# A change to a kernel

A Trainium2 kernel in Tile. Each change is traced through the code before it is run; then its result is given, and at the end why.

## The inputs

The reference program's inputs, by name, type and shape:

~~~text
L0_attn_hidden_states: float32 [16, 512, 256]
L0_attn_W_in: float32 [256, 1024]
L0_attn_conv_w: float32 [4, 512]
L0_attn_conv_b: float32 [512]
L0_attn_W_x: float32 [512, 48]
L0_attn_W_dt: float32 [16, 512]
L0_attn_b_dt: float32 [512]
L0_attn_A_log: float32 [512, 16]
L0_attn_D: float32 [512]
L0_attn_W_out: float32 [512, 256]
L0_ffn_w_gate: float32 [704, 256]
L0_ffn_w_up: float32 [704, 256]
L0_ffn_w_down: float32 [256, 704]
L1_attn_Wq: float32 [256, 256]
L1_attn_bq: float32 [256]
L1_attn_Wk: float32 [256, 256]
L1_attn_bk: float32 [256]
L1_attn_Wv: float32 [256, 256]
L1_attn_bv: float32 [256]
L1_attn_Wo: float32 [256, 256]
L1_attn_bo: float32 [256]
L1_ffn_base_w: float32 [256, 256]
L1_ffn_base_b: float32 [256]
L1_ffn_lora_A: float32 [256, 8]
L1_ffn_lora_B: float32 [8, 8, 256]
L1_ffn_router_w: float32 [8, 256]
L1_ffn_router_b: float32 [8]
~~~

## The kernel

This version passes the check below. Parts that the changes do not touch are left out, as marked.

~~~python
from contextlib import ExitStack
import concourse.bass as bass
import concourse.tile as tile
from concourse import mybir
from concourse._compat import with_exitstack
from concourse.masks import make_identity
F32 = mybir.dt.float32
BF16 = mybir.dt.bfloat16
AF = mybir.ActivationFunctionType
ALU = mybir.AluOpType
AX = mybir.AxisListType
PSUM = bass.MemoryType.PSUM
P = 128
NB, SEQ, D = 16, 512, 256
NC4 = SEQ // P
KD = D // P
DFF = 704
KF = 6
BLK = 16
DI = 512
NDC = DI // P
NS = 16
DTR = 16
DCONV = 4
NH, HD = 16, 16
NE, NR = 8, 8
NX = NE * NR + 1
EPS = 1e-5
MASKED = -1e30
# ... lines 30 to 61 left out
):
    nc = tc.nc
    const = ctx.enter_context(tc.tile_pool(name="const", bufs=1))
    lnp = ctx.enter_context(tc.tile_pool(name="ln", bufs=2))
    ident = const.tile([P, P], F32, name="ident")
    make_identity(nc, ident)
    ones = const.tile([1, P], F32, name="ones")
    nc.gpsimd.memset(ones, 1.0)
    eps = const.tile([P, 1], F32, name="eps")
    nc.gpsimd.memset(eps, EPS)
    xs = []
    for b in range(NB):
        xb = const.tile([P, NC4, D], F32, name=f"x{b}", tag=f"x{b}")
        xs.append(xb)
    def load_x(b):
        nc.sync.dma_start(out=xs[b], in_=hidden[b].rearrange("(c p) d -> p c d", p=P))
    def store_x(b):
        nc.sync.dma_start(out=out[b].rearrange("(c p) d -> p c d", p=P), in_=xs[b])
    def layernorm(b):
        x = xs[b]
        st = lnp.tile([P, NC4, 6], F32, name="st", tag="st")
        mv = lnp.tile([P, NC4, 2], F32, name="mv", tag="mv")
# ... lines 84 to 86 left out
        sd = lnp.tile([P, NC4], F32, name="sd", tag="sd")
        nc.scalar.activation(sd, mv[:, :, 1], AF.Sqrt, bias=eps)
        rs = lnp.tile([P, NC4], F32, name="rs", tag="rs")
        nc.vector.reciprocal(rs, sd)
        xh = lnp.tile([P, NC4, D], F32, name="xh", tag="xh")
        for c in range(NC4):
# ... lines 93 to 95 left out
            )
        return xh
    def transpose_seq(xh, dst, psum_pool, tag):
        for k in range(KD):
            pt = psum_pool.tile([P, SEQ], F32, name="pt", tag=tag)
            for c in range(NC4):
                nc.tensor.transpose(
                    pt[:, c * P : (c + 1) * P], xh[:, c, k * P : (k + 1) * P], ident
                )
            nc.scalar.copy(dst[:, k, :], pt)
    BIG = float(2 ** 22)
    def quantise(pool, src, dst, n):
# ... lines 108 to 110 left out
        ns = pool.tile([P, nb], F32, name="ns", tag="q_ns")
        nc.vector.tensor_reduce(
            ns, s3, axis=AX.X, op=ALU.max, apply_absolute_value=True
        )
        nc.vector.tensor_scalar(ns, ns, -1.0 / 6.0, -1e-12, op0=ALU.mult, op1=ALU.min)
        ri = pool.tile([P, nb], F32, name="ri", tag="q_ri")
        nc.vector.reciprocal(ri, ns)
        nc.vector.tensor_scalar(ri, ri, 2.0 ** -24 - 1.0, None, op0=ALU.mult)
        v = pool.tile([P, n], F32, name="v", tag="q_v")
# ... lines 120 to 123 left out
        c = pool.tile([P, n], F32, name="c", tag="q_c")
# ... lines 125 to 131 left out
    def ffn_weights(wpool):
        wgT = wpool.tile([P, KD, DFF], F32, name="wgT")
        wuT = wpool.tile([P, KD, DFF], F32, name="wuT")
        wdT = wpool.tile([P, KF, D], F32, name="wdT")
        with tc.tile_pool(name="wq", bufs=1) as wq, tc.tile_pool(
            name="wq_ps", bufs=2, space=PSUM
        ) as wps:
            nfull = DFF // P
            rest = DFF - nfull * P
            for src, dst in ((w_gate, wgT), (w_up, wuT)):
                raw = wq.tile([P, KF, D], F32, name="raw", tag="raw", bufs=2)
# ... lines 143 to 148 left out
                q = wq.tile([P, KF, D], F32, name="q", tag="q", bufs=2)
# ... lines 150 to 154 left out
                for k in range(KD):
                    for c0, c1 in ((0, 4), (4, KF)):
                        pt = wps.tile([P, 4, P], F32, name="pt", tag="pt")
                        for c in range(c0, c1):
                            nc.tensor.transpose(
                                pt[:, c - c0, :], q[:, c, k * P : (k + 1) * P], ident
                            )
# ... lines 162 to 166 left out
            raw = wq.tile([P, KD, DFF], F32, name="rawd", tag="raw", bufs=2)
            nc.sync.dma_start(out=raw, in_=w_down.rearrange("(c p) k -> p c k", p=P))
            q = wq.tile([P, KD, DFF], F32, name="qd", tag="q", bufs=2)
# ... lines 170 to 174 left out
            for f in range(KF):
                fw = min(P, DFF - f * P)
                pt = wps.tile([P, 4, P], F32, name="pt", tag="pt")
                for c in range(KD):
                    nc.tensor.transpose(
                        pt[:fw, c, :], q[:, c, f * P : f * P + fw], ident
                    )
                nc.scalar.copy(
                    wdT[:fw, f, :].rearrange("p (c m) -> p c m", c=KD), pt[:fw, :KD, :]
                )
        return wgT, wuT, wdT
    def ffn_phase(weights, first):
        wgT, wuT, wdT = weights
        HF = DFF // 2
        with tc.tile_pool(name="f", bufs=2) as fp, tc.tile_pool(
            name="f_ps", bufs=2, space=PSUM
        ) as ps:
            xTs, hs, hqs = {}, {}, {}
            def make_x(b):
                xh = layernorm(b)
                xq = fp.tile([P, NC4, D], F32, name="xq", tag="xq")
                yield from quantise(
                    fp, xh.rearrange("p c d -> p (c d)"),
                    xq.rearrange("p c d -> p (c d)"), NC4 * D,
                )
                yield
                xT = fp.tile([P, KD, SEQ], F32, name="xT", tag="xT")
                transpose_seq(xq, xT, ps, "tr")
                xTs[b] = xT
            def make_h(b, pair, j):
                xT, h = xTs[b], hs[b, pair]
                c = pair * 2 + j
                for half in range(2):
                    cols = slice(half * HF, (half + 1) * HF)
                    g = ps.tile([P, HF], F32, name="g", tag="g")
                    u = ps.tile([P, HF], F32, name="u", tag="u")
                    for dst, w in ((g, wgT), (u, wuT)):
                        for k in range(KD):
                            nc.tensor.matmul(
                                dst, lhsT=xT[:, k, c * P : (c + 1) * P],
                                rhs=w[:, k, cols], start=(k == 0), stop=(k == KD - 1),
                            )
                    sl = fp.tile([P, HF], F32, name="sl", tag="sl", bufs=3)
                    nc.scalar.activation(sl, g, AF.Silu)
                    nc.vector.tensor_tensor(h[:, j, cols], sl, u, op=ALU.mult)
            def quantise_h(b, pair):
                h = hs.pop((b, pair))
                hq = fp.tile([P, 2, DFF], F32, name="hq", tag="hq")
                hqs[b, pair] = hq
                yield from quantise(
                    fp, h.rearrange("p c f -> p (c f)"),
                    hq.rearrange("p c f -> p (c f)"), 2 * DFF,
                )
            def make_o(b, pair, j):
                hq = hqs[b, pair]
                c = pair * 2 + j
                hT = fp.tile([P, KF, P], F32, name="hT", tag="hT")
                for f0, f1 in ((0, 4), (4, KF)):
                    pt = ps.tile([P, 4, P], F32, name="pt", tag="tr")
                    for f in range(f0, f1):
                        fw = min(P, DFF - f * P)
                        nc.tensor.transpose(
                            pt[:fw, f - f0, :], hq[:, j, f * P : f * P + fw], ident
                        )
# ... lines 239 to 243 left out
                o = ps.tile([P, D], F32, name="o", tag="o")
                for f in range(KF):
                    fw = min(P, DFF - f * P)
                    nc.tensor.matmul(
                        o, lhsT=hT[:fw, f, :], rhs=wdT[:fw, f, :],
                        start=(f == 0), stop=(f == KF - 1),
# ... lines 250 to 257 left out
            for _ in make_x(0):
                pass
            units = [(b, pair) for b in range(NB) for pair in range(2)]
            ahead = iter(())
            for n in range(len(units) + 2):
                H = units[n] if n < len(units) else None
                Q = units[n - 1] if 0 <= n - 1 < len(units) else None
                O = units[n - 2] if n >= 2 else None
                if H and H[1] == 0:
                    if first and H[0] + 3 < NB:
                        load_x(H[0] + 3)
                    ahead = make_x(H[0] + 1) if H[0] + 1 < NB else iter(())
                quant = quantise_h(*Q) if Q else iter(())
                if H:
                    hs[H] = fp.tile([P, 2, DFF], F32, name="h", tag="h")
# ... lines 273 to 280 left out
                if O:
                    make_o(*O, 1)
                    del hqs[O]
                next(ahead, None)
    def mamba_phase():
        with tc.tile_pool(name="mw", bufs=1) as mw, tc.tile_pool(
            name="m1", bufs=1
        ) as m1, tc.tile_pool(name="m2", bufs=2) as m2, tc.tile_pool(
            name="m_y", bufs=1, space=PSUM
        ) as ps_y, tc.tile_pool(name="m_c", bufs=1, space=PSUM) as ps_c, tc.tile_pool(
            name="m_da", bufs=2, space=PSUM
        ) as ps_da, tc.tile_pool(name="m_ps", bufs=1, space=PSUM) as ps, tc.tile_pool(
            name="m_d", bufs=2, space=bass.MemoryType.DRAM
        ) as md:
            w_in = mw.tile([P, KD, 2 * DI], F32, name="w_in")
            nc.sync.dma_start(out=w_in, in_=W_in.rearrange("(k p) f -> p k f", p=P))
            PW = 80
            w_x = mw.tile([P, NDC, PW], F32, name="w_x")
# ... lines 299 to 305 left out
            w_dt = mw.tile([DTR, DI], F32, name="w_dt")
            nc.sync.dma_start(out=w_dt, in_=W_dt)
            w_out = mw.tile([P, NDC, D], F32, name="w_out")
            nc.sync.dma_start(out=w_out, in_=W_out.rearrange("(c p) f -> p c f", p=P))
            cw = mw.tile([P, NDC, DCONV], F32, name="cw")
            nc.sync.dma_start(out=cw, in_=conv_wT.rearrange("(c p) k -> p c k", p=P))
            a_neg = mw.tile([P, NDC, NS], F32, name="a_neg")
# ... lines 313 to 316 left out
            for name, src in (("cb", conv_b), ("bdt", b_dt), ("dsk", D_skip)):
                t = mw.tile([P, NDC], F32, name=name)
                nc.sync.dma_start(out=t, in_=src.rearrange("(c p) -> p c", p=P))
                vecs[name] = t
            dskd = mw.tile([P, NDC, P], F32, name="dskd")
# ... lines 322 to 326 left out
            def in_proj(xT, f):
                p = ps.tile([P, SEQ], F32, name="p", tag="mm")
                for k in range(KD):
                    nc.tensor.matmul(
                        p, lhsT=w_in[:, k, f * P : (f + 1) * P], rhs=xT[:, k, :],
                        start=(k == 0), stop=(k == KD - 1),
                    )
                return p
            def fetch_b(b, n):
                t = m2.tile([P, SEQ], F32, name="bt", tag="bt", bufs=3)
                nc.sync.dma_start(
                    out=t, in_=state[b][4][n : n + 1, :].to_broadcast([P, SEQ])
                )
                brows[b, n] = t
            def prepare(b):
                xh = layernorm(b)
                yield
                xT = m1.tile([P, KD, SEQ], F32, name="xT", tag="xT", bufs=2)
# ... lines 345 to 347 left out
                u = m1.tile([P, NDC, SEQ], F32, name="u", tag="u")
                for c in range(NDC):
                    xp = m1.tile([P, SEQ + DCONV - 1], F32, name="xp", tag="xp", bufs=2)
                    nc.gpsimd.memset(xp[:, : DCONV - 1], 0.0)
                    p = in_proj(xT, c)
                    nc.scalar.copy(xp[:, DCONV - 1 :], p)
# ... lines 354 to 369 left out
                pp = ps.tile([PW, SEQ], F32, name="pp", tag="mm")
                for c in range(NDC):
                    nc.tensor.matmul(
                        pp, lhsT=w_x[:, c, :], rhs=u[:, c, :],
                        start=(c == 0), stop=(c == NDC - 1),
                    )
                proj = m2.tile([PW, SEQ], F32, name="proj", tag="proj")
                nc.scalar.copy(proj, pp)
                bd = md.tile([NS, SEQ], F32, name="bd", tag="bd")
                nc.sync.dma_start(out=bd, in_=proj[32 : 32 + NS, :])
                yield
                dt = m2.tile([P, NDC, SEQ], F32, name="dt", tag="dt")
                dtu = m2.tile([P, NDC, SEQ], F32, name="dtu", tag="dtu")
                for c in range(NDC):
                    p = ps.tile([P, SEQ], F32, name="p", tag="mm")
                    nc.tensor.matmul(
                        p, lhsT=w_dt[:, c * P : (c + 1) * P], rhs=proj[:DTR, :],
                        start=True, stop=True,
                    )
                    bdt = vecs["bdt"][:, c : c + 1]
# ... lines 390 to 396 left out
                for c in range(NDC):
                    e = dtu[:, c, :]
                    lg = m1.tile([P, SEQ], F32, name="lg", tag="lg", bufs=2)
                    nc.scalar.activation(lg, e, AF.Ln, bias=1.0)
                    w1 = m1.tile([P, SEQ], F32, name="w1", tag="w1", bufs=2)
# ... lines 402 to 406 left out
                    )
                    nc.gpsimd.tensor_tensor(w1, e, w1, op=ALU.subtract)
                    nc.gpsimd.tensor_tensor(lg, lg, w1, op=ALU.add)
                    nc.gpsimd.tensor_tensor(dt[:, c, :], dt[:, c, :], lg, op=ALU.add)
                    nc.gpsimd.tensor_tensor(e, dt[:, c, :], u[:, c, :], op=ALU.mult)
                    if c == 1:
                        yield
                state[b] = (u, proj, dt, dtu, bd)
            zss = {}
            def gate(b):
                xT = xTs.pop(b)
                zs = m1.tile([P, NDC, SEQ], F32, name="zs", tag="zs")
                for c in range(NDC):
                    p = in_proj(xT, NDC + c)
                    nc.scalar.activation(zs[:, c, :], p, AF.Silu)
                zss[b] = zs
            def finish(b, y):
                zs = zss.pop(b)
                del state[b]
                for half in range(2):
                    cs = slice(2 * half, 2 * half + 2)
# ... lines 428 to 430 left out
                for t in range(0, NC4, 2):
                    o = ps.tile([P, 2, D], F32, name="o", tag="mm")
                    for j in range(2):
                        for c in range(NDC):
                            nc.tensor.matmul(
                                o[:, j, :], lhsT=zs[:, c, (t + j) * P : (t + j + 1) * P],
                                rhs=w_out[:, c, :], start=(c == 0), stop=(c == NDC - 1),
# ... lines 438 to 440 left out
            def c_row(b, n):
                proj = state[b][1]
                p = ps_c.tile([P, SEQ], F32, name="cp", tag="cp")
                nc.tensor.matmul(
                    p, lhsT=ident[64 : 64 + NS, 64 + n : 65 + n].to_broadcast([NS, P]),
                    rhs=proj[64 : 64 + NS, :], start=True, stop=True,
                )
                return p
            for _ in prepare(0):
                pass
            for n in range(2):
                fetch_b(0, n)
            for b in range(NB):
                ahead = prepare(b + 1) if b + 1 < NB else iter(())
                u, _, dt, dtu, _ = state[b]
                y = ps_y.tile([P, NDC, SEQ], F32, name="y", tag="y")
                for c in range(NDC):
                    nc.tensor.matmul(
                        y[:, c, :], lhsT=dskd[:, c, :], rhs=u[:, c, :], start=True, stop=False
                    )
                late = None
                def weigh(h, half, n, cp):
                    nc.vector.tensor_tensor(
                        h, h, cp.unsqueeze(1).to_broadcast([P, 2, SEQ]), op=ALU.mult
                    )
                    for j in range(2):
                        nc.tensor.matmul(
                            y[:, 2 * half + j, :], lhsT=ident, rhs=h[:, j, :],
                            start=False, stop=(n == NS - 1),
                        )
                for n in range(NS):
                    if n + 2 < NS:
                        fetch_b(b, n + 2)
                    bs = brows.pop((b, n))
                    cp = None
                    for half in range(2):
                        cs = slice(2 * half, 2 * half + 2)
                        bx = m2.tile([P, 2, SEQ], F32, name="bx", tag="bx")
                        nc.gpsimd.tensor_tensor(
                            bx, dtu[:, cs, :],
                            bs.unsqueeze(1).to_broadcast([P, 2, SEQ]), op=ALU.mult,
                        )
                        h = m2.tile([P, 2, SEQ], F32, name="h", tag="h", bufs=3)
                        for j in range(2):
                            c = 2 * half + j
                            da = ps_da.tile([P, SEQ], F32, name="da", tag="da")
# ... lines 487 to 507 left out
    def lora_weights(wpool):
        wb = wpool.tile([P, KD, D], F32, name="lw_base")
        nc.sync.dma_start(out=wb, in_=base_wT.rearrange("(k p) f -> p k f", p=P))
        wr = wpool.tile([P, KD, NE + NR], F32, name="lw_small")
# ... lines 512 to 517 left out
        lb = wpool.tile([NX, D], F32, name="lw_B")
# ... lines 519 to 523 left out
        br = wpool.tile([1, NE + NR], F32, name="lw_br")
        nc.vector.memset(br, 0.0)
        nc.sync.dma_start(out=br[:, :NE], in_=router_b.unsqueeze(0))
        return wb, wr, lb, br
    def lora_phase(weights, last):
        wb, wr, lb, br = weights
        with tc.tile_pool(name="l", bufs=2) as lp, tc.tile_pool(
            name="l_ps", bufs=2, space=PSUM
        ) as ps:
            def part_g(b):
                xh = layernorm(b)
                xT = lp.tile([P, KD, SEQ], F32, name="xT", tag="xT")
                transpose_seq(xh, xT, ps, "tr")
                sm = ps.tile([P, NC4, NE + NR], F32, name="sm", tag="sm")
                for c in range(NC4):
                    for k in range(KD):
                        nc.tensor.matmul(
                            sm[:, c, :], lhsT=xT[:, k, c * P : (c + 1) * P],
                            rhs=wr[:, k, :], start=(k == 0), stop=False,
                        )
                    nc.tensor.matmul(sm[:, c, :], lhsT=ones, rhs=br, start=False, stop=True)
                s = lp.tile([P, NC4, NE + NR], F32, name="s", tag="s")
                nc.vector.tensor_copy(s, sm)
                lg, mid = s[:, :, :NE], s[:, :, NE:]
                mx = lp.tile([P, NC4], F32, name="mx", tag="mx")
                nc.vector.tensor_reduce(mx, lg, axis=AX.X, op=ALU.max)
                ex = lp.tile([P, NC4, NE], F32, name="ex", tag="ex")
                nc.vector.tensor_tensor(
                    ex, lg, mx.unsqueeze(2).to_broadcast([P, NC4, NE]), op=ALU.subtract
                )
                nc.scalar.activation(ex, ex, AF.Exp)
                nc.vector.tensor_reduce(mx, ex, axis=AX.X, op=ALU.add)
                nc.vector.reciprocal(mx, mx)
                gt = lp.tile([P, NC4, NE], BF16, name="gt", tag="gt")
                nc.vector.tensor_tensor(
                    gt, ex, mx.unsqueeze(2).to_broadcast([P, NC4, NE]), op=ALU.mult
                )
                cb = lp.tile([P, NC4, NX], F32, name="cb", tag="cb")
                nc.gpsimd.memset(cb[:, :, NE * NR :], 1.0)
                for c in range(NC4):
                    nc.vector.tensor_tensor(
# ... lines 565 to 567 left out
                    )
                return xT, cb
            def part_o(b, xT, cb):
                pt = ps.tile([NX, SEQ], F32, name="pt", tag="ct")
                for c in range(NC4):
                    nc.tensor.transpose(
                        pt[:, c * P : (c + 1) * P], cb[:, c, :], ident
                    )
                cT = lp.tile([NX, SEQ], F32, name="cT", tag="cT")
                nc.scalar.copy(cT, pt)
                for c in range(NC4):
                    o = ps.tile([P, D], F32, name="o", tag="o")
                    tok = slice(c * P, (c + 1) * P)
                    for k in range(KD):
                        nc.tensor.matmul(
                            o, lhsT=xT[:, k, tok], rhs=wb[:, k, :], start=(k == 0), stop=False
                        )
                    nc.tensor.matmul(o, lhsT=cT[:, tok], rhs=lb, start=False, stop=True)
                    xc = xs[b][:, c, :]
                    nc.vector.scalar_tensor_tensor(
                        xc, o, 0.5, xc, op0=ALU.mult, op1=ALU.add
                    )
                if last:
                    store_x(b)
            made = part_g(0)
            for b in range(NB):
                cur = made
                if b + 1 < NB:
                    made = part_g(b + 1)
                part_o(b, *cur)
    def attn_phase():
        RS, RM = HD, HD + 1
        NJ = NH // 4
        HV = HD + 1
        VW = NH * HV + 16
        EOFF = (0, 512, 896, 1152)
        EW = 1280
        with tc.tile_pool(name="aw", bufs=1) as aw, tc.tile_pool(
            name="a", bufs=2
        ) as ap, tc.tile_pool(name="a_s", bufs=3, space=PSUM) as ps_s, tc.tile_pool(
            name="a_ps", bufs=2, space=PSUM
        ) as ps:
            wqk = []
            for name, w in (("q", Wq), ("k", Wk)):
                t = aw.tile([P, KD, NH, 32], F32, name=f"w{name}")
                nc.vector.memset(t, 0.0)
                for k in range(KD):
                    nc.sync.dma_start(
                        out=t[:, k, :, :HD],
                        in_=w[k * P : (k + 1) * P, :].rearrange("p (h e) -> p h e", e=HD),
                    )
                wqk.append(t.rearrange("p k h e -> p k (h e)"))
            wvo = []
            for name, w in (("v", Wv), ("o", Wo)):
                t = aw.tile([P, KD, D], F32, name=f"w{name}")
                nc.sync.dma_start(out=t, in_=w.rearrange("(k p) f -> p k f", p=P))
                wvo.append(t)
            bvb = aw.tile([P, D], F32, name="bvb")
            nc.sync.dma_start(out=bvb, in_=bv.unsqueeze(0).to_broadcast([P, D]))
            bob = aw.tile([P, D], F32, name="bob")
            nc.sync.dma_start(out=bob, in_=bo.unsqueeze(0).to_broadcast([P, D]))
            bq_t = aw.tile([P, NJ], F32, name="bq_t")
            nc.vector.memset(bq_t, 0.0)
            bk_t = aw.tile([P, NJ], F32, name="bk_t")
            nc.vector.memset(bk_t, 0.0)
            for bt, bias in ((bq_t, bq), (bk_t, bk)):
                src = bias.rearrange("(j i e) -> i e j", i=4, e=HD)
                for i in range(4):
                    nc.sync.dma_start(out=bt[32 * i : 32 * i + HD, :], in_=src[i])
            nc.vector.tensor_scalar(bq_t, bq_t, 0.25, None, op0=ALU.mult)
            prow = aw.tile([P, 1], F32, name="prow")
            nc.gpsimd.iota(
                prow, pattern=[[0, 1]], base=0, channel_multiplier=1,
                allow_small_or_imprecise_dtypes=True,
            )
            for i in range(1, 4):
                rows = prow[32 * i : 32 * i + 32, :]
                nc.vector.tensor_scalar(rows, rows, -32.0 * i, None, op0=ALU.add)
            is_s = aw.tile([P, 1], F32, name="is_s")
            nc.vector.tensor_scalar(is_s, prow, float(RS), None, op0=ALU.is_equal)
            neg_m = aw.tile([P, 1], F32, name="neg_m")
            nc.vector.tensor_scalar(
                neg_m, prow, float(RM), -1.0, op0=ALU.is_equal, op1=ALU.mult
            )
            nc.vector.tensor_scalar(bq_t, bq_t, is_s, None, op0=ALU.add)
            slope = aw.tile([P, NJ], F32, name="slope")
            for h in range(NH):
                i, j = h % 4, h // 4
                nc.vector.memset(
                    slope[32 * i : 32 * i + 32, j : j + 1], 2.0 ** (-8.0 / NH * (h + 1))
                )
            nc.vector.tensor_scalar(slope, slope, is_s, None, op0=ALU.mult)
            nc.vector.tensor_scalar(bk_t, bk_t, neg_m, None, op0=ALU.add)
            pos = aw.tile([P, SEQ], F32, name="pos")
            nc.gpsimd.iota(
                pos, pattern=[[1, SEQ]], base=0, channel_multiplier=0,
                allow_small_or_imprecise_dtypes=True,
            )
            kadd = aw.tile([P, NJ, SEQ], F32, name="kadd")
            for j in range(NJ):
                nc.vector.tensor_scalar(
                    kadd[:, j, :], pos, slope[:, j : j + 1], bk_t[:, j : j + 1],
                    op0=ALU.mult, op1=ALU.add,
                )
            id16 = aw.tile([P, P], BF16, name="id16")
            nc.vector.tensor_copy(id16, ident)
            mask = aw.tile([P, P], BF16, name="mask")
            nc.vector.memset(mask, 0.0)
            nc.gpsimd.affine_select(
                out=mask, in_=mask, compare_op=ALU.is_ge, fill=MASKED, base=0,
                pattern=[[-1, P]], channel_multiplier=1,
            )
            mask_k = aw.tile([P, P], BF16, name="mask_k")
            nc.vector.memset(mask_k, 0.0)
            nc.gpsimd.affine_select(
                out=mask_k, in_=mask_k, compare_op=ALU.is_ge, fill=MASKED, base=0,
                pattern=[[1, P]], channel_multiplier=-1,
            )
            mxs, vas = [], []
            for r in range(3):
                if r < 2:
                    mx = aw.tile([P, NC4, 4, 32], F32, name=f"mx{r}")
                    nc.gpsimd.memset(mx, 0.0)
                    mxs.append(mx)
                va = aw.tile([P, NC4, VW], F32, name=f"va{r}")
                nc.gpsimd.memset(va, 1.0)
                vas.append(va)
            qs, ks = {}, {}
            def project(b):
                xh = layernorm(b)
                nc.gpsimd.tensor_tensor(
                    xs[b], xs[b], bob.unsqueeze(1).to_broadcast([P, NC4, D]), op=ALU.add
                )
                xT = ap.tile([P, KD, SEQ], F32, name="xT", tag="xT")
                transpose_seq(xh, xT, ps, "mm")
                yield
                for half in range(2):
                    p = ps.tile([P, 2, D], F32, name="p", tag="mm")
                    for c in range(2):
                        t = 2 * half + c
                        for k in range(KD):
                            nc.tensor.matmul(
                                p[:, c, :], lhsT=xT[:, k, t * P : (t + 1) * P],
                                rhs=wvo[0][:, k, :], start=(k == 0), stop=(k == KD - 1),
                            )
                    dst = vas[b % 3][:, 2 * half : 2 * half + 2, : NH * HV]
                    nc.vector.tensor_tensor(
                        dst.rearrange("p c (h e) -> p c h e", e=HV)[:, :, :, :HD],
                        p.rearrange("p c (h e) -> p c h e", e=HD),
                        bvb.rearrange("p (h e) -> p h e", e=HD).unsqueeze(1).to_broadcast(
                            [P, 2, NH, HD]
                        ),
                        op=ALU.add,
                    )
                    yield
                for j in range(NJ):
                    cols = slice(j * P, (j + 1) * P)
                    p = ps.tile([P, SEQ], F32, name="p", tag="mm")
                    for k in range(KD):
                        nc.tensor.matmul(
                            p, lhsT=wqk[0][:, k, cols], rhs=xT[:, k, :],
                            start=(k == 0), stop=(k == KD - 1),
                        )
                    q = ap.tile([P, SEQ], F32, name="q", tag="q", bufs=6)
                    nc.scalar.activation(
                        q, p, AF.Identity, bias=bq_t[:, j : j + 1], scale=0.25
                    )
                    qs[b, j] = q
                    yield
                    p = ps.tile([P, SEQ], F32, name="p", tag="mm")
                    for k in range(KD):
                        nc.tensor.matmul(
                            p, lhsT=wqk[1][:, k, cols], rhs=xT[:, k, :],
                            start=(k == 0), stop=(k == KD - 1),
                        )
                    kk = ap.tile([P, SEQ], F32, name="kk", tag="kk", bufs=6)
                    nc.vector.tensor_tensor(kk, p, kadd[:, j, :], op=ALU.add)
                    ks[b, j] = kk
                    yield
            def peak_step(b, j, part, pair):
                q, k = qs[b, j], ks[b, j]
                mx = mxs[(b * NJ + j) % 2]
                s = ps_s.tile([P, 2, SEQ], F32, name="s", tag="s")
                tiles = (((0, 0), (1, P)), ((2, 0),), ((3, 0),))[part]
                for n, (t, off) in enumerate(tiles):
                    ln = (t + 1) * P
                    for i in range(2):
                        r0 = 32 * (2 * pair + i)
                        nc.tensor.matmul(
                            s[:, i, off : off + ln],
                            lhsT=q[r0 : r0 + HD + 1, t * P : (t + 1) * P],
                            rhs=k[r0 : r0 + HD + 1, :ln],
                            start=(n == 0), stop=False, skip_group_check=True,
                        )
                for i in range(2):
                    for t, off in tiles:
                        nc.tensor.matmul(
                            s[:, i, off + t * P : off + (t + 1) * P], lhsT=id16, rhs=mask,
                            start=False, stop=True, skip_group_check=True,
                        )
                for t, off in tiles:
                    nc.vector.tensor_reduce(
                        mx[:, t, 2 * pair : 2 * pair + 2, RM],
                        s[:, :, off : off + (t + 1) * P], axis=AX.X, op=ALU.max,
                    )
            def peak_rows(b, j):
                mx = mxs[(b * NJ + j) % 2]
                p = ps.tile([P, SEQ], F32, name="p", tag="mm")
                for t in range(NC4):
                    nc.tensor.transpose(
                        p[:, t * P : (t + 1) * P],
                        mx[:, t, :, :].rearrange("p i e -> p (i e)"), ident,
                    )
                q = qs[b, j]
                nc.vector.tensor_tensor(q, q, p, op=ALU.add)
            def weigh_step(b, j, part, pair, eT):
                q, k = qs[b, j], ks[b, j]
                s = ps_s.tile([P, 2, SEQ], F32, name="s", tag="s")
                chunks = ((0,), (1,), (2, 3))[part]
                e0 = EOFF[chunks[0]]
                for n, c in enumerate(chunks):
                    off = EOFF[c] - e0
                    w = SEQ - c * P
                    for i in range(2):
                        r0 = 32 * (2 * pair + i)
                        nc.tensor.matmul(
                            s[:, i, off : off + w],
                            lhsT=k[r0 : r0 + HD + 2, c * P : (c + 1) * P],
                            rhs=q[r0 : r0 + HD + 2, c * P :],
                            start=(n == 0), stop=False, skip_group_check=True,
                        )
                for i in range(2):
                    for c in chunks:
                        off = EOFF[c] - e0
                        nc.tensor.matmul(
                            s[:, i, off : off + P], lhsT=id16, rhs=mask_k,
                            start=False, stop=True, skip_group_check=True,
                        )
                w = 512 if part == 0 else 384
                nc.scalar.activation(
                    eT[:, 2 * pair : 2 * pair + 2, e0 : e0 + w], s[:, :, :w], AF.Exp
                )
            def apply_part(b, j, eT, o, chunks):
                va = vas[b % 3]
                for c in chunks:
                    for i in range(4):
                        h = 4 * j + i
                        nc.tensor.matmul(
                            o[32 * i : 32 * i + 32, c * P :],
                            lhsT=va[:, c, h * HV : h * HV + 32],
                            rhs=eT[:, i, EOFF[c] : EOFF[c] + SEQ - c * P],
                            start=(c == 0), stop=(c == NC4 - 1),
                        )
            def divide(j, o, os):
                oT = ap.tile([P, SEQ], F32, name="oT", tag="oT")
                nc.scalar.copy(oT, o)
                yield
                p = ps.tile([P, NC4, 4, 32], F32, name="p", tag="mm")
                for t in range(NC4):
                    nc.tensor.transpose(
                        p[:, t, :, :].rearrange("p i e -> p (i e)"),
                        oT[:, t * P : (t + 1) * P], ident,
                    )
                ri = ap.tile([P, NC4, 4], F32, name="ri", tag="ri")
                nc.vector.reciprocal(ri, p[:, :, :, HD])
                nc.vector.tensor_tensor(
                    os[:, :, 64 * j : 64 * j + 64].rearrange("p t (i e) -> p t i e", e=HD),
                    p[:, :, :, :HD],
                    ri.unsqueeze(3).to_broadcast([P, NC4, 4, HD]), op=ALU.mult,
                )
                yield
            def close(b, os):
                oT = ap.tile([P, KD, SEQ], F32, name="oTk", tag="oTk", bufs=1)
                for k in range(KD):
                    p = ps.tile([P, SEQ], F32, name="p", tag="mm")
                    for t in range(NC4):
                        nc.tensor.transpose(
                            p[:, t * P : (t + 1) * P], os[:, t, k * P : (k + 1) * P], ident
                        )
                    nc.scalar.copy(oT[:, k, :], p)
                    yield
                for half in range(2):
                    r = ps.tile([P, 2, D], F32, name="r", tag="mm")
                    for c in range(2):
                        t = 2 * half + c
                        for k in range(KD):
                            nc.tensor.matmul(
                                r[:, c, :], lhsT=oT[:, k, t * P : (t + 1) * P],
                                rhs=wvo[1][:, k, :], start=(k == 0), stop=(k == KD - 1),
                            )
                    xc = xs[b][:, 2 * half : 2 * half + 2, :]
                    nc.vector.tensor_tensor(xc, xc, r, op=ALU.add)
                    yield
            units = [(b, j) for b in range(NB) for j in range(NJ)]
            for _ in project(0):
                pass
            ahead = iter(())
            eTs, oss, side = {}, {}, []
            def aside(n):
                for _ in range(n):
                    while side:
                        if next(side[0], side) is side:
                            side.pop(0)
                            continue
                        break
                    else:
                        next(ahead, None)
            for u in range(len(units) + 2):
                A = units[u] if u < len(units) else None
                C = units[u - 1] if 0 <= u - 1 < len(units) else None
                Dn = units[u - 2] if u >= 2 else None
                if A and A[1] == 0:
                    for _ in ahead:
                        pass
                    ahead = project(A[0] + 1) if A[0] + 1 < NB else iter(())
                steps = [(part, pair) for part in range(3) for pair in range(2)]
                if C:
                    eTs[C] = ap.tile([P, 4, EW], F32, name="eT", tag="eT")
                if Dn:
                    if Dn[1] == 0:
                        oss[Dn[0]] = ap.tile([P, NC4, D], F32, name="os", tag="os")
                    o = ps.tile([P, SEQ], F32, name="o", tag="mm")
                    apply_part(*Dn, eTs[Dn], o, (0, 1))
                for n, (part, pair) in enumerate(steps):
                    if A:
                        peak_step(*A, part, pair)
                    if n == 0:
                        if C:
                            peak_rows(*C)
                        if Dn:
                            apply_part(*Dn, eTs[Dn], o, (2, 3))
                            side.append(divide(Dn[1], o, oss[Dn[0]]))
                            aside(1)
                            del eTs[Dn]
                            if Dn[1] == NJ - 1:
                                side.append(close(Dn[0], oss.pop(Dn[0])))
                    if C:
                        weigh_step(*C, part, pair, eTs[C])
                    if n:
                        aside(1)
            while side:
                aside(1)
    with tc.tile_pool(name="fw", bufs=1) as fw:
        weights = ffn_weights(fw)
        ffn_phase(weights, True)
        mamba_phase()
        ffn_phase(weights, False)
    lw = ctx.enter_context(tc.tile_pool(name="lw", bufs=1))
    weights = lora_weights(lw)
    lora_phase(weights, False)
    attn_phase()
    lora_phase(weights, True)
_INS = [
    "L0_attn_hidden_states",
    "L0_attn_W_in",
    "L0_attn_conv_w",
    "L0_attn_conv_b",
    "L0_attn_W_x",
    "L0_attn_W_dt",
    "L0_attn_b_dt",
    "L0_attn_A_log",
    "L0_attn_D",
# ... lines 930 to 948 left out
_TRANSPOSED = {"L0_attn_conv_w", "L1_ffn_base_w", "L1_ffn_router_w"}
_OUTS = [((NB, SEQ, D), "float32")]
def kernel(**inputs):
# ... lines 952 to 955 left out
    from concourse.bass_utils import run_bass_kernel_spmd as _run
    nc = _bacc.Bacc("TRN2", target_bir_lowering=False, num_devices=1)
    arrays, args = {}, []
    for name in _INS:
# ... lines 960 to 962 left out
        args.append(
            nc.dram_tensor(
# ... lines 965 to 967 left out
    for i, (shape, dtype) in enumerate(_OUTS):
        dt = _mybir.dt.from_np(_np.dtype(dtype))
        args.append(nc.dram_tensor(f"out_{i}_dram", shape, dt, kind="ExternalOutput").ap())
    with _tile.TileContext(nc) as tc:
        macaron_kernel(tc, *args)
    r = _run(nc, [arrays], core_ids=[0])
    got = tuple(r.results[0][f"out_{i}_dram"] for i in range(len(_OUTS)))
    return got[0]
~~~

## The check

Each version is built for the chip and then run in the instruction-level simulator with its race detector on. The run must end, and the outputs must be finite and agree with the reference within bounds. A version can fail by a data race, a semaphore race, a deadlock, NaN or inf, wrong values, a read of memory that it has not written, or a refusal by the build. The simulator fills memory that was never written with NaN and refuses most reads of bytes that still belong to an earlier tile. Tile gives a tile its slot at its first write; tiles of one tag take their slots in the order in which the code first writes them, while other ready work may be reordered; a deadlock over slots is found when the kernel is built. The race detector takes semaphore waits and drains, with what follows from them, as order. Queue order serves between TensorE's matmuls and transposes, except in the row-tile case below; on another engine it does not order a compute instruction's write after an earlier compute instruction's read, whatever the distance. It also counts as data races, when nothing orders them, two engines on one PSUM bank and 32-partition quadrant, reads included; two matmuls from different row tiles of one tiling mode into one bank and quadrant; and two Pool instructions in which different Q7 cores both read or both write the same 16 partitions, the cores being counted from each operand's start partition. A wait on an engine's compute instruction covers its earlier compute instructions. Most reads of SBUF or PSUM bytes last written under another tensor's name are refused, padding included.

## Change 1, to the kernel above

~~~diff
--- before.py
+++ after.py
@@ -600,8 +600,10 @@
         NJ = NH // 4
         HV = HD + 1
         VW = NH * HV + 16
-        EOFF = (0, 512, 896, 1152)
+        EOFF = (0, 512, 1024, 896)
         EW = 1280
+        PEAK = (((3, 0),), ((2, 0),), ((1, 0), (0, 2 * P)))
+        WEIGH = ((0,), (1,), (2, 3))
         with tc.tile_pool(name="aw", bufs=1) as aw, tc.tile_pool(
             name="a", bufs=2
         ) as ap, tc.tile_pool(name="a_s", bufs=3, space=PSUM) as ps_s, tc.tile_pool(
@@ -671,18 +673,13 @@
                 )
             id16 = aw.tile([P, P], BF16, name="id16")
             nc.vector.tensor_copy(id16, ident)
-            mask = aw.tile([P, P], BF16, name="mask")
+            mask = aw.tile([P, 2, P], BF16, name="mask")
             nc.vector.memset(mask, 0.0)
-            nc.gpsimd.affine_select(
-                out=mask, in_=mask, compare_op=ALU.is_ge, fill=MASKED, base=0,
-                pattern=[[-1, P]], channel_multiplier=1,
-            )
-            mask_k = aw.tile([P, P], BF16, name="mask_k")
-            nc.vector.memset(mask_k, 0.0)
-            nc.gpsimd.affine_select(
-                out=mask_k, in_=mask_k, compare_op=ALU.is_ge, fill=MASKED, base=0,
-                pattern=[[1, P]], channel_multiplier=-1,
-            )
+            for i in range(2):
+                nc.gpsimd.affine_select(
+                    out=mask[:, i, :], in_=mask[:, i, :], compare_op=ALU.is_ge,
+                    fill=MASKED, base=0, pattern=[[-1, P]], channel_multiplier=1,
+                )
             mxs, vas = [], []
             for r in range(3):
                 if r < 2:
@@ -744,28 +741,31 @@
                     nc.vector.tensor_tensor(kk, p, kadd[:, j, :], op=ALU.add)
                     ks[b, j] = kk
                     yield
-            def peak_step(b, j, part, pair):
+            def peak_score(b, j, part, pair):
                 q, k = qs[b, j], ks[b, j]
-                mx = mxs[(b * NJ + j) % 2]
                 s = ps_s.tile([P, 2, SEQ], F32, name="s", tag="s")
-                tiles = (((0, 0), (1, P)), ((2, 0),), ((3, 0),))[part]
-                for n, (t, off) in enumerate(tiles):
+                for n, (t, off) in enumerate(PEAK[part]):
                     ln = (t + 1) * P
                     for i in range(2):
                         r0 = 32 * (2 * pair + i)
                         nc.tensor.matmul(
                             s[:, i, off : off + ln],
-                            lhsT=q[r0 : r0 + HD + 1, t * P : (t + 1) * P],
-                            rhs=k[r0 : r0 + HD + 1, :ln],
+                            lhsT=q[r0 : r0 + 32, t * P : (t + 1) * P],
+                            rhs=k[r0 : r0 + 32, :ln],
                             start=(n == 0), stop=False, skip_group_check=True,
                         )
+                return s
+            def peak_max(b, j, part, pair, s):
+                mx = mxs[(b * NJ + j) % 2]
+                t, off = PEAK[part][0]
+                w = len(PEAK[part]) * P
                 for i in range(2):
-                    for t, off in tiles:
-                        nc.tensor.matmul(
-                            s[:, i, off + t * P : off + (t + 1) * P], lhsT=id16, rhs=mask,
-                            start=False, stop=True, skip_group_check=True,
-                        )
-                for t, off in tiles:
+                    nc.tensor.matmul(
+                        s[:, i, off + t * P : off + t * P + w], lhsT=id16,
+                        rhs=mask.rearrange("p i e -> p (i e)")[:, :w],
+                        start=False, stop=True, skip_group_check=True,
+                    )
+                for t, off in PEAK[part]:
                     nc.vector.tensor_reduce(
                         mx[:, t, 2 * pair : 2 * pair + 2, RM],
                         s[:, :, off : off + (t + 1) * P], axis=AX.X, op=ALU.max,
@@ -780,33 +780,35 @@
                     )
                 q = qs[b, j]
                 nc.vector.tensor_tensor(q, q, p, op=ALU.add)
-            def weigh_step(b, j, part, pair, eT):
+            def weigh_score(b, j, part, pair):
                 q, k = qs[b, j], ks[b, j]
                 s = ps_s.tile([P, 2, SEQ], F32, name="s", tag="s")
-                chunks = ((0,), (1,), (2, 3))[part]
-                e0 = EOFF[chunks[0]]
-                for n, c in enumerate(chunks):
+                e0 = EOFF[WEIGH[part][-1]]
+                for n, c in enumerate(WEIGH[part]):
                     off = EOFF[c] - e0
                     w = SEQ - c * P
                     for i in range(2):
                         r0 = 32 * (2 * pair + i)
                         nc.tensor.matmul(
                             s[:, i, off : off + w],
-                            lhsT=k[r0 : r0 + HD + 2, c * P : (c + 1) * P],
-                            rhs=q[r0 : r0 + HD + 2, c * P :],
-                            start=(n == 0), stop=False, skip_group_check=True,
-                        )
-                for i in range(2):
-                    for c in chunks:
-                        off = EOFF[c] - e0
-                        nc.tensor.matmul(
-                            s[:, i, off : off + P], lhsT=id16, rhs=mask_k,
-                            start=False, stop=True, skip_group_check=True,
-                        )
+                            lhsT=k[r0 : r0 + 32, c * P : (c + 1) * P],
+                            rhs=q[r0 : r0 + 32, c * P :],
+                            start=(n == 0), stop=(n == len(WEIGH[part]) - 1),
+                            skip_group_check=True,
+                        )
+                return s
+            def weigh_exp(b, j, part, pair, s, eT):
+                e0 = EOFF[WEIGH[part][-1]]
                 w = 512 if part == 0 else 384
                 nc.scalar.activation(
                     eT[:, 2 * pair : 2 * pair + 2, e0 : e0 + w], s[:, :, :w], AF.Exp
                 )
+                for c in WEIGH[part]:
+                    d = eT[:, 2 * pair : 2 * pair + 2, EOFF[c] : EOFF[c] + P]
+                    nc.gpsimd.affine_select(
+                        out=d, in_=d, compare_op=ALU.is_ge, fill=0.0, base=0,
+                        pattern=[[0, 2], [1, P]], channel_multiplier=-1,
+                    )
             def apply_part(b, j, eT, o, chunks):
                 va = vas[b % 3]
                 for c in chunks:
@@ -889,20 +891,23 @@
                     o = ps.tile([P, SEQ], F32, name="o", tag="mm")
                     apply_part(*Dn, eTs[Dn], o, (0, 1))
                 for n, (part, pair) in enumerate(steps):
+                    if n == 0 and C:
+                        peak_rows(*C)
                     if A:
-                        peak_step(*A, part, pair)
-                    if n == 0:
-                        if C:
-                            peak_rows(*C)
-                        if Dn:
-                            apply_part(*Dn, eTs[Dn], o, (2, 3))
-                            side.append(divide(Dn[1], o, oss[Dn[0]]))
-                            aside(1)
-                            del eTs[Dn]
-                            if Dn[1] == NJ - 1:
-                                side.append(close(Dn[0], oss.pop(Dn[0])))
+                        sp = peak_score(*A, part, pair)
                     if C:
-                        weigh_step(*C, part, pair, eTs[C])
+                        sw = weigh_score(*C, part, 1 - pair)
+                    if A:
+                        peak_max(*A, part, pair, sp)
+                    if C:
+                        weigh_exp(*C, part, 1 - pair, sw, eTs[C])
+                    if n == 0 and Dn:
+                        apply_part(*Dn, eTs[Dn], o, (2, 3))
+                        side.append(divide(Dn[1], o, oss[Dn[0]]))
+                        aside(1)
+                        del eTs[Dn]
+                        if Dn[1] == NJ - 1:
+                            side.append(close(Dn[0], oss.pop(Dn[0])))
                     if n:
                         aside(1)
             while side:
~~~

### Trace

1. The diff, hunk by hunk.
- Constants: EOFF becomes (0, 512, 1024, 896); PEAK and WEIGH tables appear.
- Masks: `mask` becomes [P, 2, P] BF16, filled by two selects; `mask_k` goes.
- `peak_step` splits into `peak_score` (tag "s", rows r0 to r0+32) and `peak_max` (one mask matmul per bank, then the reductions).
- `weigh_step` splits into `weigh_score` (tag "s", no mask matmul) and `weigh_exp` (Exp into eT, then a Pool `affine_select` on eT).
- Unit loop: `peak_rows` comes first, both scores precede both evacuations, weigh takes `1 - pair`, and `apply_part(... (2, 3))` moves after `weigh_exp` at n == 0.

2. PEAK offsets, bank of 512 fp32 columns. Part 0: t=3, off 0, ln 512; mask at 384:512, w=128. Part 1: t=2, columns 0:384; mask 256:384. Part 2: t=1 at 0:256 and t=0 at 256:384; the mask starts at 0+128 with w=256, so it covers 128:256 (the diagonal of t=1) and 256:384 (the diagonal of t=0). Both halves of `mask` hold the same triangle. In part 2 the second matmul has start False on columns that the first did not write; the bits there are clear after the first one's start, so it overwrites, as the Trainium skill's PSUM page states. The reductions read 0:256 and 256:384. The layout is sound.

3. WEIGH offsets. Part 0: e0=0, c=0, w=512. Part 1: e0=512, w=384. Part 2: e0=EOFF[3]=896; c=2 gives off 128, w=256, columns 128:384; c=3 gives off 0, w=128, columns 0:128. c=2 starts, c=3 overwrites clear bits. Exp reads `s[:, :, :384]`, all written, into eT 896:1280. `apply_part` reads EOFF[2] as 1024:1280 and EOFF[3] as 896:1024. These agree, and 0:1280 of eT is written by three parts and both pairs.

4. Do the wider operands, 32 rows in place of 17 or 18, bring in junk? q is written on all 128 partitions by `nc.scalar.activation(q, p, AF.Identity, ...)`, kk by a full add. The weights are memset to 0 above HD, so rows 18 to 31 of q and kk are zero. Row RM=17 has k = -1; in peak q there is 0, since `peak_rows` for that unit comes one trip later. `mx` is memset to 0 except column RM, so `peak_rows` adds zeros elsewhere. The extra products are 0.

5. Row tiles in one bank. i=0 writes bank 0 from row tile 2*pair, i=1 writes bank 1 from row tile 2*pair+1; within one s tile no bank gets two row tiles. The mask matmul uses 128 rows, another tiling mode, in queue order. A slot passed to another pair waits for its readers: the reductions, or the Exp, which itself waits for the last score matmul, covering the earlier ones. Peak and weigh tiles live at once hold different slots, hence different banks.

6. Slots of "s", bufs=3. First writes go sp0, sw0, sp1, sw1. sp1 takes the third slot; sw1 needs one that is free again, sp0's or sw0's, released by `peak_max` or by `weigh_exp` of n=0, both coded earlier. Nothing before those releases needs sw1. PSUM is 3×2 + 2 = 8 banks. Tag "mm", bufs=2: o holds one, `peak_rows` p takes the other and is released by the add into q. The next aside step finds it free, and o is released by `divide`'s copy. No cycle appears.

7. `peak_rows(*C)` reads mx of parity u-1 and `peak_max` of A writes parity u. C's q is changed after its own peak scores of trip u-1 and before `weigh_score` of C. At u=0 only A runs; at a middle trip all three run; at the last only Dn runs, and `sp`, `sw` stay unused. eT of C is first written at n=0 before Dn's chunks 2 and 3 are read; with bufs=2 it takes the slot of unit u-3, whose reads ended at trip u-1.

8. The new select: SBUF operand on Pool, legal; d is [P, 2, 128], pattern [[0, 2], [1, P]], multiplier -1, so it keeps query - key >= 0, the causal side. In and out start at partition 0, so each core keeps its own 16. The Exp before it and `apply_part` after it are cross-engine dependencies that Tile sees on eT.

9. What does Exp now see above the diagonal? Formerly -1e30 was added before Exp. Now the raw future scores reach `nc.scalar.activation(..., AF.Exp)`. The exponent is content + slope*key - max, where max covers only causal keys. Head 0 has slope 2.0 ** (-8/16) = 0.7071. For chunk 0, query 0, key 127: max is the score of key 0, so the exponent is 0.7071*127 = 89.80 plus a content difference. ln of the fp32 maximum is 88.72. Distance 126 gives 89.10; 125 gives 88.39.

10. Is that corner actually computed? Part 0 of weigh takes keys 0:128 against queries 0:512, so query 0 with key 127 lies in s. The same corner recurs in four diagonal blocks and 16 batches: 64 at distance 127 and 128 at distance 126, for unit j=0, i=0. A content difference would have to stay below about -1.1 at every distance-127 corner to avoid overflow. The inputs are not printed, but that over 64 corners is unlikely. So inf lands in eT as the output of Exp.

11. Does a line remove it? The select with fill=0.0 replaces those entries before `apply_part`, so the products on the output path stay finite and the final values should agree. The inf nonetheless exists in a written tile, and the select reads it. Whether the run tolerates an infinity that is selected away is not settled by the code; NaN or inf is listed among the ways a version fails, without restriction to outputs.

12. Remaining: `mask` takes the bytes of the two old masks, so space does not grow there. Project and the layernorm lines left out are not touched.

13. Weighing. Layout, slots, row tiles and order all close. The one live fault is the overflow of head 0's unmasked diagonal corner in Exp, nearly certain to arise and met at the first weigh step that takes pair 0, with the select as the only thing that could make it harmless. The forecast is a stop on a non-finite value, with a pass as the alternative if such intermediates are tolerated.

Verdict before the run: it produces NaN or inf (chance of passing: 37 in 100).

### Result

The version produced NaN or inf.

~~~text
NonfiniteError: dt.float32@s_19527_set:[[1024, 128], [1, 1024]]_acted has 10 nonfinite elements, 0.00762939453125%
~~~

## Trying a fix

Steps 9 and 10 found it. `_acted` on a 128 by 1024 view of `s` fits the Exp at `w = 512`, part 0; 10 of 131072 elements is 0.00763 percent. A finite Exp needs a cap on the diagonal blocks beforehand; the Pool select can stay.

~~~diff
--- before.py
+++ after.py
@@ -801,4 +801,6 @@
                 e0 = EOFF[WEIGH[part][-1]]
                 w = 512 if part == 0 else 384
+                diag = s[:, :, : len(WEIGH[part]) * P]
+                nc.vector.tensor_scalar(diag, diag, 60.0, None, op0=ALU.min)
                 nc.scalar.activation(
                     eT[:, 2 * pair : 2 * pair + 2, e0 : e0 + w], s[:, :, :w], AF.Exp
~~~

All future keys lie in columns 0:128 of parts 0 and 1 and 0:256 of part 2. Capped at 60, their Exp is about 1e26, finite, and the select zeroes it. Causal exponents are at most about 0 and stay unchanged. No slot is added. The vector write in PSUM puts one more engine between the matmuls and Exp, which Tile orders. A race or another fault hidden by the early stop remains possible. Chance of passing: 86 in 100.

The patched version passed the check.

The run confirms that with the diagonal capped at 60 before Exp, the whole check passes; the patched version was not run on a chip. The patch cures the fault for the check: no infinity arises, and the Pool select still zeroes the capped entries. It gives up a direct step from the matmuls to Exp, which now waits for a Vector instruction too. A mask matmul before Exp, as in the first kernel, is another place.

## Why change 1 failed

The deciding rule, no nonfinite result of an activation even in an intermediate that is later replaced, comes from the message. A peak taken over causal keys bounds only causal exponents. Before the change the `mask_k` matmul protected the same Exp line: it added `MASKED` to the future scores, so Exp gave 0. By the code the select replaces every overflowed entry before `apply_part`, so a chip's outputs would probably be unharmed; not run.

On a chip. Only the checker objects to this; by the code and the pages no harm to the result on a chip follows (not run).

The trace in hindsight. The forecast was right. Step 9 decided it: 0.7071 × 127 = 89.80 and 0.7071 × 126 = 89.10 exceed 88.72; these recount, as do step 10's 64 and 128 corner elements. Step 10 rested on a guess about content differences in inputs that are not printed; the result bears it out. Position alone puts only three entries of one such tile above 88.72, one at distance 127 and two at distance 126, so at least seven of the message's ten also needed a positive content difference. Step 11 left open whether an infinity that is later selected away is tolerated: the message settles that the check does not tolerate it. The pass of the patched version agrees with step 11 that the final values hold with the select after Exp, and with the layout, slot and ordering findings of steps 2 to 7, whose lines it keeps unchanged.

To carry over. When a causal mask moves from before an Exp to after it, compute the largest exponent among the entries to be discarded, position bias included, against ln of the fp32 maximum (88.72); the subtracted peak bounds only the entries it was taken over.
